# A change to a kernel

A Trainium2 kernel in Tile for eight cores. Each change is traced through the code before it is run; then its result is given, and at the end why.

## The inputs

From the reference program:

~~~python
kernel_name = 'mk_xattn_ffn_d1_seqx_r4_385b17'
~~~

The reference program's inputs, by name, type and shape, before any split over the cores:

~~~text
x: bfloat16 [8, 256, 256]
ctx_1024: bfloat16 [8, 256, 256]
L0_xattn_w_q: bfloat16 [256, 256]
L0_xattn_w_k: bfloat16 [256, 256]
L0_xattn_w_v: bfloat16 [256, 256]
L0_ffn_base_W: bfloat16 [256, 256]
L0_ffn_base_b: bfloat16 [256]
L0_ffn_disc_mu: bfloat16 [8, 256]
L0_ffn_disc_sigma: bfloat16 [8, 256]
L0_ffn_down_W: bfloat16 [8, 256, 64]
L0_ffn_down_b: bfloat16 [8, 64]
L0_ffn_up_W: bfloat16 [8, 64, 256]
L0_ffn_up_b: bfloat16 [8, 256]
L0_ffn_conv_W: bfloat16 [8, 256, 256]
L0_ffn_conv_b: bfloat16 [8, 256]
~~~

## The kernel

This version passes the check below.

~~~python
import concourse.bass as bass
import concourse.tile as tile
from concourse import mybir
from concourse.kernels.custom_comms.operand import get_peer_info
from concourse.libnrt import PhysicalAddress
from contextlib import ExitStack
BF = mybir.dt.bfloat16
F32 = mybir.dt.float32
ACTF = mybir.ActivationFunctionType
ALU = mybir.AluOpType
AX = mybir.AxisListType
ET = mybir.EngineType
ALL = ("core_a", "core_b", "hbm")
EPS = 1e-5
def input_shard_spec():
    return {
        "x": (ALL, None, None),
        "ctx_1024": (ALL, None, None),
        "L0_ffn_up_W": (ALL, None, None),
        "L0_ffn_up_b": (ALL, None),
        "L0_ffn_conv_W": (ALL, None, None),
        "L0_ffn_conv_b": (ALL, None),
    }
def kernel(tc, ins, outs):
    nc = tc.nc
    out = outs[0]
    ins = {k: a[tuple(slice(None) for _ in a.shape)] for k, a in ins.items()}
    x, ctx = ins["x"], ins["ctx_1024"]
    wq, wk, wv = ins["L0_xattn_w_q"], ins["L0_xattn_w_k"], ins["L0_xattn_w_v"]
    bw, bb = ins["L0_ffn_base_W"], ins["L0_ffn_base_b"]
    mu, sg = ins["L0_ffn_disc_mu"], ins["L0_ffn_disc_sigma"]
    dw, db = ins["L0_ffn_down_W"], ins["L0_ffn_down_b"]
    uw, ub = ins["L0_ffn_up_W"], ins["L0_ffn_up_b"]
    cw, cb = ins["L0_ffn_conv_W"], ins["L0_ffn_conv_b"]
    with ExitStack() as es:
        sb = es.enter_context(tc.tile_pool(name="sb", bufs=1))
        ps = es.enter_context(tc.tile_pool(name="ps", bufs=1, space=bass.MemoryType.PSUM))
        V, A, G, PE, SP = nc.vector, nc.scalar, nc.gpsimd, nc.tensor, nc.sync
        def T(shape, dt, name):
            return sb.tile(shape, dt, name=name)
        cnt = [0]
        def P(dt, tag):
            cnt[0] += 1
            return ps.tile([128, 512 if dt == F32 else 1024], dt, name=f"p{cnt[0]}_{tag}", tag=tag, bufs=1)
        def v2(p, n=256):
            return p[:, : 2 * n].rearrange("p (c n) -> p c n", c=2)
        x_sb = T([128, 2, 256], BF, "x_sb")
        ctx_sb = T([128, 2, 256], BF, "ctx_sb")
        wk_sb = T([128, 2, 256], BF, "wk_sb")
        wq_sb = T([128, 2, 256], BF, "wq_sb")
        wv_sb = T([128, 2, 256], BF, "wv_sb")
        bw_sb = T([128, 2, 256], BF, "bw_sb")
        cw_sb = T([128, 2, 256], BF, "cw_sb")
        uw_sb = T([128, 256], BF, "uw_sb")
        dw_sb = T([128, 2, 8, 64], BF, "dw_sb")
        mt_in = T([128, 256], BF, "mt_in")
        db_in = T([128, 128], BF, "db_in")
        b2_sb = T([128, 256], BF, "b2_sb")
        wt = T([128, 256], BF, "wt")
        ident = T([128, 128], BF, "ident")
        umask = T([128, 128], BF, "umask")
        onesf = T([128, 1], F32, "onesf")
        uwT = T([128, 2, 2, 64], BF, "uwT")
        halves = T([128, 2], F32, "halves")
        eps256 = T([128, 1], F32, "eps256")
        def rows(ap):
            return ap.rearrange("(c p) h -> p c h", p=128)
        def kdim(ap):
            return ap.rearrange("(p c) h -> p c h", c=2)
        with tc.manual_schedule(engines={ET.PE, ET.DVE, ET.Activation, ET.SP, ET.Pool}):
            V.memset(wt[:], 1.0)
            for t_ in (mt_in, db_in, b2_sb, uw_sb):
                V.memset(t_[:], 0.0)
            SP.dma_start(out=x_sb[:], in_=rows(x[0]))
            SP.dma_start(out=ctx_sb[:], in_=rows(ctx[0]))
            SP.dma_start(out=wk_sb[:], in_=kdim(wk))
            SP.dma_start(out=wq_sb[:], in_=kdim(wq))
            SP.dma_start(out=wv_sb[:], in_=kdim(wv))
            SP.dma_start(out=cw_sb[:], in_=rows(cw[0]))
            SP.dma_start(out=uw_sb[0:64, :], in_=uw[0])
            SP.dma_start(out=bw_sb[:], in_=rows(bw))
            for c in range(2):
                SP.dma_start(out=dw_sb[:, c], in_=dw.rearrange("e (p c) r -> c p e r", c=2)[c])
            par = A.partition_id() & 1
            A.preload_act_table_set("natural_log_exp_and_others")
            G.affine_select(
                out=ident[:], in_=wt[:, :128], compare_op=ALU.is_equal, fill=0.0, base=0,
                pattern=[[-1, 128]], channel_multiplier=1,
            )
            G.dma_start(out=mt_in[0:8, :], in_=mu)
            G.dma_start(out=mt_in[8:16, :], in_=sg)
            G.dma_start(out=mt_in[16:17, :], in_=ub)
            G.dma_start(out=db_in[0:4, :], in_=db.rearrange("(a b) r -> a (b r)", b=2))
            G.dma_start(out=b2_sb[0:1, :], in_=cb)
            G.dma_start(out=b2_sb[1:2, :], in_=bb.unsqueeze(0))
            V.memset(umask[:], 0.0)
            G.affine_select(
                out=umask[:], in_=umask[:], compare_op=ALU.is_ge, fill=-1e30, base=0,
                pattern=[[-1, 128]], channel_multiplier=1,
            )
            V.memset(onesf[:], 1.0)
            V.memset(eps256[:], EPS * 256)
            b_all = T([128, 8, 256], BF, "b_all")
            V.memset(halves[:], 0.0)
            V.memset(halves[0:64, 0:1], 1.0)
            V.memset(halves[64:128, 1:2], 1.0)
            V.memset(b_all[:], 0.0)
            warm = P(F32, "u0")
            def fill(n, w=None):
                w = warm if w is None else w
                for _ in range(n):
                    PE.matmul(w[:, :256], wt[:, :128], wt[:], start=True, stop=True)
            fill(10)
            st1 = T([128, 2, 6], F32, "st1")
            mv1 = T([128, 2, 2], F32, "mv1")
            xm = T([128, 1], F32, "xm")
            junk = T([128, 256], BF, "junk")
            xc = T([128, 2, 256], BF, "xc")
            A.activation(junk[:], x_sb[:, 1, :], ACTF.Copy, scale=1.0 / 256, accum_out=xm[:])
            V.bn_stats(st1[:, 0, :], x_sb[:, 0, :])
            V.bn_aggr(mv1[:, 0, :], st1[:, 0, :])
            V.tensor_scalar(out=xc[:, 1, :], in0=x_sb[:, 1, :], scalar1=xm[:], scalar2=None, op0=ALU.subtract)
            V.tensor_scalar(out=xc[:, 0, :], in0=x_sb[:, 0, :], scalar1=mv1[:, 0, 0:1], scalar2=None, op0=ALU.subtract)
            def tr(pt, src, rc):
                for c in range(2):
                    PE.transpose(
                        pt[:, c, rc * 128 : rc * 128 + 128],
                        src.rearrange("t (p c) -> t c p", c=2)[:, c, :],
                        ident[:],
                    )
            pc = [P(BF, "tp0"), P(BF, "sc0")]
            for c in range(2):
                for t in range(2):
                    PE.transpose(
                        pc[c][:, t * 128 : (t + 1) * 128],
                        ctx_sb[:, t, :].rearrange("t (p c) -> t c p", c=2)[:, c, :], ident[:],
                    )
            ctxT = T([128, 2, 256], BF, "ctxT")
            A.copy(ctxT[:, 0, :], pc[0][:, :256])
            V.tensor_copy(ctxT[:, 1, :], pc[1][:, :256])
            px = v2(P(BF, "tp1"))
            for t in (1, 0):
                tr(px, xc[:, t, :], t)
            xT = T([128, 2, 256], BF, "xT")
            V.tensor_copy(xT[:], px)
            V.bn_stats(st1[:, 1, :], x_sb[:, 1, :])
            V.bn_aggr(mv1[:, 1, :], st1[:, 1, :])
            pk = [P(F32, "mm0"), P(F32, "mm1")]
            kT = T([128, 2, 256], BF, "kT")
            for mc in range(2):
                for c in range(2):
                    PE.matmul(
                        pk[mc][:, :256], wk_sb[:, c, mc * 128 : (mc + 1) * 128], ctxT[:, c, :],
                        start=c == 0, stop=c == 1,
                    )
            A.copy(kT[:, 0, :], pk[0][:, :256])
            V.tensor_copy(kT[:, 1, :], pk[1][:, :256])
            qT = T([128, 2, 256], BF, "qT")
            ln1 = T([128, 2], F32, "ln1")
            rs1 = T([128, 2], F32, "rs1")
            for t in (0, 1):
                tt = slice(t * 128, (t + 1) * 128)
                pq = [P(F32, "sc0" if t else "u0"), P(F32, "sc1" if t else "u1")]
                for mc in range(2):
                    for c in range(2):
                        PE.matmul(
                            pq[mc][:, :128], wq_sb[:, c, mc * 128 : (mc + 1) * 128], xT[:, c, tt],
                            start=c == 0, stop=c == 1,
                        )
                for mc in range(2):
                    (V.tensor_copy if t else A.copy)(qT[:, mc, tt], pq[mc][:, :128])
            A.activation(ln1[:], mv1[:, :, 1], ACTF.Ln, bias=eps256[:], scale=256.0)
            A.activation(rs1[:], ln1[:], ACTF.Exp, scale=-0.5)
            pcw = v2(P(BF, "tp0"))
            for t in range(2):
                tr(pcw, cw_sb[:, t, :], t)
            cwT = T([128, 2, 256], BF, "cwT")
            A.copy(cwT[:], pcw)
            pu = v2(P(BF, "tp1"), 128)
            tr(pu, uw_sb[:], 0)
            A.copy(uwT[:], pu[:, :, :64].unsqueeze(2).to_broadcast([128, 2, 2, 64]))
            bwT = T([128, 2, 256], BF, "bwT")
            sc = [None, None]
            for t in (0, 1):
                n = 128 * (t + 1)
                s = P(F32, f"mm{t}")
                sc[t] = s
                if t:
                    for c in range(2):
                        PE.matmul(s[:, :128], qT[:, c, 128:], kT[:, c, :128], start=c == 0, stop=c == 1)
                PE.matmul(s[:, n - 128 : n], ident[:], umask[:], start=True, stop=False)
                for c in range(2):
                    PE.matmul(
                        s[:, n - 128 : n], qT[:, c, t * 128 : (t + 1) * 128], kT[:, c, n - 128 : n],
                        start=False, stop=c == 1,
                    )
            pv = v2(P(F32, "u1"))
            for mc in range(2):
                for c in range(2):
                    PE.matmul(
                        pv[:, mc, :], ctxT[:, c, mc * 128 : (mc + 1) * 128], wv_sb[:, c, :],
                        start=c == 0, stop=c == 1,
                    )
            pmisc = P(BF, "sc0")
            pm_ = pmisc[:, :256].rearrange("p (c r) -> p c r", c=2)
            pdb = pmisc[:, 256:384]
            tr(pm_, mt_in[:], 0)
            PE.transpose(pdb, db_in[:], ident[:])
            pdb = pdb[:, 0:4]
            v = T([128, 2, 256], BF, "v")
            ubT = T([128, 2], BF, "ubT")
            pmz = P(F32, "sc1")
            pbi = pmz[:, 256:]
            for c in range(2):
                PE.matmul(
                    pmz[:, :256], uwT[:, c].rearrange("p a r -> p (a r)"), cwT[:, c, :],
                    start=c == 0, stop=c == 1,
                )
            pbw = v2(P(BF, "tp0"))
            for t in range(2):
                tr(pbw, bw_sb[:, t, :], t)
            nm = T([128, 2], F32, "nm")
            nm2 = T([128, 2], F32, "nm2")
            rsum = T([128, 2], F32, "rsum")
            rinv = T([128, 2], F32, "rinv")
            erq = T([128, 2], F32, "erq")
            pr = T([128, 2, 256], BF, "pr")
            xr = T([128, 2, 256], BF, "xr")
            pT = T([128, 3, 128], BF, "pT")
            mtT = T([128, 2, 17], F32, "mtT")
            dbT = T([128, 4], F32, "dbT")
            mz = T([128, 256], BF, "mz")
            mb = T([1, 256], BF, "mb")
            for t in (0, 1):
                n = 128 * (t + 1)
                c1 = slice(t, t + 1)
                V.tensor_reduce(nm[:, c1], sc[t][:, :n], axis=AX.X, op=ALU.max, negate=True)
                V.tensor_mul(nm2[:, c1], nm[:, c1], rs1[:, c1])
                A.activation(
                    pr[:, t, :n], sc[t][:, :n], ACTF.Exp, bias=nm2[:, c1], scale=rs1[:, c1],
                    accum_out=rsum[:, c1],
                )
                if t == 0:
                    A.copy(ubT[:], pm_[:, :, 16])
            V.tensor_copy(v[:, 0, :], pv[:, 0, :])
            A.copy(v[:, 1, :], pv[:, 1, :])
            pp = [P(BF, "mm0"), P(BF, "tp1")]
            u = [P(F32, "u0"), P(F32, "u1")]
            def ptr(t):
                for s in range(t + 1):
                    PE.transpose(pp[t][:, s * 128 : (s + 1) * 128], pr[:, t, s * 128 : (s + 1) * 128], ident[:])
                V.tensor_copy(
                    pT[:, t : 2 * t + 1, :], pp[t][:, : 128 * (t + 1)].rearrange("p (s n) -> p s n", n=128)
                )
            def xrs(t):
                V.tensor_scalar(
                    out=xr[:, t, :], in0=x_sb[:, t, :], scalar1=rsum[:, t : t + 1], scalar2=None, op0=ALU.mult
                )
            def xrmm(t):
                PE.matmul(u[t][:, :256], ident[:], xr[:, t, :], start=True, stop=False)
            def pvmm(t):
                for s in range(t + 1):
                    PE.matmul(u[t][:, :256], pT[:, t + s, :], v[:, s, :], start=False, stop=s == t)
            xrs(0)
            ptr(0)
            PE.matmul(pbi[:, :256], wt[:, :128], b2_sb[:], start=True, stop=False)
            for c in range(2):
                PE.matmul(
                    pbi[:, :256], ubT[:, c : c + 1].to_broadcast([128, 128]), cwT[:, c, :],
                    start=False, stop=c == 1,
                )
            xrmm(0)
            xrs(1)
            ptr(1)
            pvmm(0)
            A.activation(mz[:], pmz[:, :256], ACTF.Copy, scale=halves[:, bass.ds(par, 1)])
            A.copy(mb[:], pbi[:1, :256])
            A.copy(mtT[:], pm_[:, :, :17])
            A.copy(dbT[:], pdb)
            xrmm(1)
            m_all = T([128, 8, 256], BF, "m_all")
            with tc.collective(replica_groups=[list(range(8))], shared_outs=[m_all[:], b_all[:1]], sems=2) as cc:
                rm, rb = cc.sems
                im = cc.remote_dma_broadcast_einops(m_all[:], mz[:], remote_sem=rm, repeat="R p f -> S p R f")
                ib = cc.remote_dma_broadcast_einops(b_all[:1], mb[:], remote_sem=rb, repeat="R p f -> S p R f")
                cc.wait_inc(rm, im, acquire=[m_all[:]])
                cc.wait_inc(rb, ib, acquire=[b_all[:1]])
            tb = T([128, 3, 2, 8], F32, "tb")
            sq = T([128, 2, 8], F32, "sq")
            iv = T([128, 2, 8], F32, "iv")
            mui = T([128, 2, 8], F32, "mui")
            st2 = T([128, 2, 6], F32, "st2")
            mv2 = T([128, 2, 2], F32, "mv2")
            ln2 = T([128, 2], F32, "ln2")
            rs2 = T([128, 2], F32, "rs2")
            z = T([128, 2, 256], BF, "z")
            zq = T([128, 2, 256], BF, "zq")
            zT = T([128, 2, 256], BF, "zT")
            x1 = T([128, 2, 256], F32, "x1")
            pl = P(F32, "sc1")[:1, :8]
            pz = [v2(P(BF, "sc0"), 128), v2(P(BF, "tp1"), 128)]
            fl = P(F32, "mm0")
            V.bn_stats(st2[:, 0, :], u[0][:, :256])
            pvmm(1)
            fill(9, fl)
            V.tensor_mul(sq[:], mtT[:, :, 8:16], mtT[:, :, 8:16])
            V.scalar_tensor_tensor(
                out=erq[:], in0=rsum[:], scalar=EPS, in1=rsum[:], op0=ALU.mult, op1=ALU.mult
            )
            V.bn_aggr(mv2[:, 0, :], st2[:, 0, :])
            V.bn_stats(st2[:, 1, :], u[1][:, :256])
            V.bn_aggr(mv2[:, 1, :], st2[:, 1, :])
            V.reciprocal(iv[:], sq[:])
            G.tensor_mul(mui[:], mtT[:, :, 0:8], iv[:])
            G.tensor_mul(tb[:, 2], mui[:], mtT[:, :, 0:8])
            G.tensor_single_scalar(tb[:, 2], tb[:, 2], -256.0, op=ALU.mult)
            G.tensor_single_scalar(tb[:, 0], mui[:], 2.0, op=ALU.mult)
            G.tensor_single_scalar(tb[:, 1], iv[:], -1.0, op=ALU.mult)
            for t in (0, 1):
                c1 = slice(t, t + 1)
                A.activation(ln2[:, c1], mv2[:, t, 1:2], ACTF.Ln, bias=erq[:, c1])
                A.activation(rs2[:, c1], ln2[:, c1], ACTF.Exp, scale=-0.5)
            for t in (0, 1):
                V.tensor_scalar(
                    out=z[:, t, :], in0=u[t][:, :256], scalar1=mv2[:, t, 0:1], scalar2=rs2[:, t : t + 1],
                    op0=ALU.subtract, op1=ALU.mult,
                )
            A.activation(zq[:, 0, :], z[:, 0, :], ACTF.Square)
            V.tensor_mul(zq[:, 1, :], z[:, 1, :], z[:, 1, :])
            V.reciprocal(rinv[:], rsum[:])
            for t in (0, 1):
                tr(pz[t], z[:, t, :], 0)
                A.copy(zT[:, :, t * 128 : (t + 1) * 128], pz[t])
                if t == 0:
                    for w in (m_all, b_all):
                        PE.matmul(fl[:, :1], wt[:, :128], w[:, 0, :1], start=True, stop=True)
            h = T([128, 4, 256], BF, "h")
            ph = [P(F32, g) for g in ("mm1", "mm0", "tp1")]
            py = [None, None]
            def base(t, tag):
                py[t] = P(F32, tag)
                for c in range(2):
                    PE.matmul(
                        py[t][:, :256], zT[:, c, t * 128 : (t + 1) * 128], bwT[:, c, :],
                        start=c == 0, stop=False,
                    )
            def down(a, t):
                tt = slice(t * 128, (t + 1) * 128)
                for c in range(2):
                    PE.matmul(
                        ph[a][:, tt],
                        dw_sb[:, c].rearrange("p e r -> p (e r)")[:, 128 * a : 128 * a + 128],
                        zT[:, c, tt], start=c == 0, stop=c == 1,
                    )
            def relu(a, eng):
                if eng is A:
                    A.activation(h[:, a, :], ph[a][:, :256], ACTF.Relu, bias=dbT[:, a : a + 1])
                else:
                    V.tensor_scalar(
                        out=h[:, a, :], in0=ph[a][:, :256], scalar1=dbT[:, a : a + 1], scalar2=0.0,
                        op0=ALU.add, op1=ALU.max,
                    )
            down(0, 0)
            pst = P(F32, "sc0")[:, :4].rearrange("p (s c) -> p s c", s=2)
            for c in range(2):
                for si, src in ((0, z), (1, zq)):
                    for t in (0, 1):
                        PE.matmul(
                            pst[:, si, c : c + 1],
                            src[:, t, :].rearrange("t (p c) -> t c p", c=2)[:, c, :],
                            wt[:, :1], start=t == 0, stop=t == 1,
                        )
            S = T([128, 2, 2], F32, "S")
            V.tensor_copy(S[:], pst)
            V.tensor_scalar(out=x1[:, 0, :], in0=u[0][:, :256], scalar1=rinv[:, 0:1], scalar2=None, op0=ALU.mult)
            A.copy(bwT[:], pbw)
            down(1, 0)
            down(0, 1)
            ph.append(P(F32, "sc0"))
            relu(0, A)
            for c in range(2):
                PE.matmul(pl, onesf[:], tb[:, 2, c, :], start=c == 0, stop=False)
            for c in range(2):
                for si in range(2):
                    PE.matmul(
                        pl, S[:, si, c : c + 1], tb[:, si, c, :], start=False, stop=(c == 1 and si == 1)
                    )
            for a_ in range(1, 4):
                if a_ >= 2:
                    down(a_, 0)
                down(a_, 1)
                if a_ < 3:
                    relu(a_, A)
            mx8 = T([1, 8], F32, "mx8")
            ix8 = T([1, 8], mybir.dt.uint32, "ix8")
            V.max(mx8[:], pl)
            V.max_index(ix8[:], mx8[:], pl)
            relu(3, V)
            base(0, "u0")
            A.activation(x1[:, 1, :], u[1][:, :256], ACTF.Copy, scale=rinv[:, 1:2])
            base(1, "tp0")
            e = PE.value_load(ix8[0:1, 0:1]) & 7
            o_sb = T([128, 2, 256], BF, "o_sb")
            for t in (0, 1):
                PE.matmul(
                    py[t][:, :256], wt[:, :128], b_all[:, bass.ds(e, 1), :], start=False, stop=False
                )
            for t in (0, 1):
                PE.matmul(
                    py[t][:, :256],
                    h[:].rearrange("p a n -> p (a n)")[:, bass.ds((e & 6) * 128 + t * 128, 128)],
                    m_all[:, bass.ds(e, 1), :],
                    start=False, stop=True,
                )
            for t in (0, 1):
                V.tensor_add(o_sb[:, t, :], py[t][:, :256], x1[:, t, :])
        gath = T([128, 8, 2, 256], BF, "gath")
        pieces = [(t, p) for t in (0, 1) for p in (0, 64)]
        with tc.collective(
            replica_groups=[list(range(8))], shared_outs=[gath[:]], sems=len(pieces)
        ) as cc:
            sems = cc.sems
            for arm in tc.SwitchCoreId([ET.Pool, ET.SP]):
                r = arm.logical % 8
                root = arm.logical - r
                def addr(lg):
                    return next(
                        PhysicalAddress(arm.pa.node_id, arm.pa.rid, p)
                        for p in range(8)
                        if PhysicalAddress(arm.pa.node_id, arm.pa.rid, p).to_logical() == lg
                    )
                if r:
                    info = get_peer_info(arm.pa, addr(root))
                    for i, (t, p) in enumerate(pieces):
                        cc.remote_dma(
                            gath[p : p + 64, r, t, :], o_sb[p : p + 64, t, :], remote_sem=sems[i],
                            pid=info.peer_pid, routing_id=info.peer_routing_id,
                            dma_engine_mask=info.peer_dma_mask,
                        )
                else:
                    total = 0
                    for q in range(1, 8):
                        total += bin(get_peer_info(addr(root + q), arm.pa).peer_dma_mask & 0xFFFF).count("1")
                    cc.wait_entry_barrier(synchronizes=[gath[:]])
                    for t in (0, 1):
                        SP.dma_start(out=out[0, t * 128 : (t + 1) * 128, :], in_=o_sb[:, t, :])
                    for i, (t, p) in enumerate(pieces):
                        cc.wait_inc(sems[i], total, acquire=[gath[p : p + 64, :, t, :]])
                        SP.dma_start(
                            out=out[1:8, t * 128 + p : t * 128 + p + 64, :].rearrange("q p d -> p q d"),
                            in_=gath[p : p + 64, 1:8, t, :],
                        )
~~~

## The check

Each version is built for the chip and then run in the instruction-level simulator with its race detector on. The run must end, and the outputs must be finite and agree with the reference within bounds. A version can fail by a data race, a semaphore race, a deadlock, NaN or inf, wrong values, a read of memory that it has not written, or a refusal by the build. The simulator fills memory that was never written with NaN and refuses most reads of bytes that still belong to an earlier tile. Tile gives a tile its slot at its first write; tiles of one tag take their slots in the order in which the code first writes them, while other ready work may be reordered; a deadlock over slots is found when the kernel is built. The race detector takes semaphore waits and drains, with what follows from them, as order. Queue order serves between TensorE's matmuls and transposes, except in the row-tile case below; on another engine it does not order a compute instruction's write after an earlier compute instruction's read, whatever the distance. It also counts as data races, when nothing orders them, two engines on one PSUM bank and 32-partition quadrant, reads included; two matmuls from different row tiles of one tiling mode into one bank and quadrant; and two Pool instructions in which different Q7 cores both read or both write the same 16 partitions, the cores being counted from each operand's start partition. A wait on an engine's compute instruction covers its earlier compute instructions. Most reads of SBUF or PSUM bytes last written under another tensor's name are refused, padding included.

## Change 1, to the kernel above

~~~diff
--- before.py
+++ after.py
@@ -208,7 +208,7 @@
             PE.transpose(pdb, db_in[:], ident[:])
             pdb = pdb[:, 0:4]
             v = T([128, 2, 256], BF, "v")
-            ubT = T([128, 2], BF, "ubT")
+            mtT = T([128, 2, 17], BF, "mtT")
             pmz = P(F32, "sc1")
             pbi = pmz[:, 256:]
             for c in range(2):
@@ -227,7 +227,6 @@
             pr = T([128, 2, 256], BF, "pr")
             xr = T([128, 2, 256], BF, "xr")
             pT = T([128, 3, 128], BF, "pT")
-            mtT = T([128, 2, 17], F32, "mtT")
             dbT = T([128, 4], F32, "dbT")
             mz = T([128, 256], BF, "mz")
             mb = T([1, 256], BF, "mb")
@@ -241,9 +240,14 @@
                     accum_out=rsum[:, c1],
                 )
                 if t == 0:
-                    A.copy(ubT[:], pm_[:, :, 16])
+                    A.copy(mtT[:], pm_[:, :, :17])
             V.tensor_copy(v[:, 0, :], pv[:, 0, :])
             A.copy(v[:, 1, :], pv[:, 1, :])
+            tb = T([128, 3, 2, 8], F32, "tb")
+            sq = T([128, 2, 8], F32, "sq")
+            iv = T([128, 2, 8], F32, "iv")
+            mui = T([128, 2, 8], F32, "mui")
+            G.tensor_mul(sq[:], mtT[:, :, 8:16], mtT[:, :, 8:16])
             pp = [P(BF, "mm0"), P(BF, "tp1")]
             u = [P(F32, "u0"), P(F32, "u1")]
             def ptr(t):
@@ -266,16 +270,21 @@
             PE.matmul(pbi[:, :256], wt[:, :128], b2_sb[:], start=True, stop=False)
             for c in range(2):
                 PE.matmul(
-                    pbi[:, :256], ubT[:, c : c + 1].to_broadcast([128, 128]), cwT[:, c, :],
+                    pbi[:, :256], mtT[:, c, 16:17].to_broadcast([128, 128]), cwT[:, c, :],
                     start=False, stop=c == 1,
                 )
             xrmm(0)
             xrs(1)
+            V.reciprocal(iv[:], sq[:])
+            G.tensor_mul(mui[:], mtT[:, :, 0:8], iv[:])
+            G.tensor_mul(tb[:, 2], mui[:], mtT[:, :, 0:8])
+            G.tensor_single_scalar(tb[:, 2], tb[:, 2], -256.0, op=ALU.mult)
+            G.tensor_single_scalar(tb[:, 0], mui[:], 2.0, op=ALU.mult)
+            G.tensor_single_scalar(tb[:, 1], iv[:], -1.0, op=ALU.mult)
             ptr(1)
             pvmm(0)
             A.activation(mz[:], pmz[:, :256], ACTF.Copy, scale=halves[:, bass.ds(par, 1)])
             A.copy(mb[:], pbi[:1, :256])
-            A.copy(mtT[:], pm_[:, :, :17])
             A.copy(dbT[:], pdb)
             xrmm(1)
             m_all = T([128, 8, 256], BF, "m_all")
@@ -285,10 +294,6 @@
                 ib = cc.remote_dma_broadcast_einops(b_all[:1], mb[:], remote_sem=rb, repeat="R p f -> S p R f")
                 cc.wait_inc(rm, im, acquire=[m_all[:]])
                 cc.wait_inc(rb, ib, acquire=[b_all[:1]])
-            tb = T([128, 3, 2, 8], F32, "tb")
-            sq = T([128, 2, 8], F32, "sq")
-            iv = T([128, 2, 8], F32, "iv")
-            mui = T([128, 2, 8], F32, "mui")
             st2 = T([128, 2, 6], F32, "st2")
             mv2 = T([128, 2, 2], F32, "mv2")
             ln2 = T([128, 2], F32, "ln2")
@@ -302,20 +307,15 @@
             fl = P(F32, "mm0")
             V.bn_stats(st2[:, 0, :], u[0][:, :256])
             pvmm(1)
-            fill(9, fl)
-            V.tensor_mul(sq[:], mtT[:, :, 8:16], mtT[:, :, 8:16])
+            fill(10, fl)
+            for c in range(2):
+                PE.matmul(pl, onesf[:], tb[:, 2, c, :], start=c == 0, stop=False)
             V.scalar_tensor_tensor(
                 out=erq[:], in0=rsum[:], scalar=EPS, in1=rsum[:], op0=ALU.mult, op1=ALU.mult
             )
             V.bn_aggr(mv2[:, 0, :], st2[:, 0, :])
             V.bn_stats(st2[:, 1, :], u[1][:, :256])
             V.bn_aggr(mv2[:, 1, :], st2[:, 1, :])
-            V.reciprocal(iv[:], sq[:])
-            G.tensor_mul(mui[:], mtT[:, :, 0:8], iv[:])
-            G.tensor_mul(tb[:, 2], mui[:], mtT[:, :, 0:8])
-            G.tensor_single_scalar(tb[:, 2], tb[:, 2], -256.0, op=ALU.mult)
-            G.tensor_single_scalar(tb[:, 0], mui[:], 2.0, op=ALU.mult)
-            G.tensor_single_scalar(tb[:, 1], iv[:], -1.0, op=ALU.mult)
             for t in (0, 1):
                 c1 = slice(t, t + 1)
                 A.activation(ln2[:, c1], mv2[:, t, 1:2], ACTF.Ln, bias=erq[:, c1])
@@ -331,14 +331,14 @@
             for t in (0, 1):
                 tr(pz[t], z[:, t, :], 0)
                 A.copy(zT[:, :, t * 128 : (t + 1) * 128], pz[t])
-                if t == 0:
-                    for w in (m_all, b_all):
-                        PE.matmul(fl[:, :1], wt[:, :128], w[:, 0, :1], start=True, stop=True)
             h = T([128, 4, 256], BF, "h")
             ph = [P(F32, g) for g in ("mm1", "mm0", "tp1")]
             py = [None, None]
             def base(t, tag):
                 py[t] = P(F32, tag)
+                if t == 0:
+                    for w in (m_all, b_all):
+                        PE.matmul(py[t][:, :1], wt[:, :128], w[:, 0, :1], start=True, stop=True)
                 for c in range(2):
                     PE.matmul(
                         py[t][:, :256], zT[:, c, t * 128 : (t + 1) * 128], bwT[:, c, :],
@@ -378,8 +378,6 @@
             down(0, 1)
             ph.append(P(F32, "sc0"))
             relu(0, A)
-            for c in range(2):
-                PE.matmul(pl, onesf[:], tb[:, 2, c, :], start=c == 0, stop=False)
             for c in range(2):
                 for si in range(2):
                     PE.matmul(
~~~

### Trace

1. The diff, hunk by hunk.
 - `ubT` [128,2] BF goes; `mtT` [128,2,17] is declared there as BF. It was F32.
 - The later F32 declaration of `mtT` goes.
 - At t == 0, `A.copy(mtT[:], pm_[:, :, :17])` replaces the one-column copy (tag sc0). `tb`, `sq`, `iv`, `mui` are declared earlier, and `sq` is computed on Pool.
 - The bias matmul reads `mtT[:, c, 16:17]`. `V.reciprocal(iv)` and five Pool operations move between `xrs(1)` and `ptr(1)`; the late `mtT` copy goes.
 - The old declarations after the collective go.
 - `fill(9, fl)` becomes `fill(10, fl)`; the two `pl` matmuls on `tb[:, 2]` (tag sc1) come right after it, and the old DVE/Pool block goes.
 - The two matmuls touching `m_all` and `b_all` move from `fl` (mm0) into `base`, onto `py[0]` (u0).
 - The old place of the `pl` start goes.

2. Does BF `mtT` lose values? The source is `pmisc = P(BF, "sc0")`, filled by transposing `mt_in`, itself BF. An F32 copy of those numbers held the same BF values. `sq`, `iv`, `mui` and `tb` stay F32, and the arithmetic inside the engines is on fp32. No rounding is added. Column 16 is `ub`, BF before as well.

3. Who writes the new reads of `mtT`? The copy reads rows 0..16 of each c block: for c=0 columns 0..16 of `pmisc`, for c=1 columns 128..144. `tr(pm_, mt_in[:], 0)` writes all 128 columns of both. `mt_in` was zeroed and rows 0..7, 8..15 and 16 loaded from `mu`, `sg` and `ub`. The full [128,2,17] of `mtT` is thus written before its first reader, `G.tensor_mul(sq...)`. Sigma occupies columns 8:16, exactly the divisor slice, so no zero padding enters the reciprocal.

4. Is `mtT[:, c, 16:17]` a legal stationary operand? Its element offsets are 16 and 33, or bytes 32 and 66, relative to the tile. Both are multiples of 2, and the Trainium skill's SBUF page asks only alignment to the element size. The broadcast has shape [128,128], as `ubT[:, c : c + 1]` had, and K=128 in both operands. The values match the old `ubT`.

5. Can Pool take the new `sq` product? `sq` and `mtT` both lie in SBUF, so the ban on PSUM for GpSimd is respected. Inputs are BF and the output F32; the second product mixes BF `mtT` with F32 `iv`. Elementwise operands convert through fp32. All operands start at partition 0, so each Q7 core stays on its own 16 partitions; no cross-core access arises.

6. The chain of dependencies is ACT copy → Pool `sq` → DVE `iv` → Pool `mui` → Pool `tb`. Could it wait in a circle? DVE meets `V.reciprocal(iv[:], sq[:])` after `xrs(1)`. Pool's `sq` needs only the ACT copy, which follows the exp of t=0. That exp needs `nm2` for t=0, issued on DVE long before. ACT's later exp for t=1 needs DVE's `nm2` for t=1, also before the reciprocal. PE's `ptr(1)` needs `pr` from ACT; DVE's copy of it comes after the reciprocal. Every edge points backward in the written order.

7. Are the Pool operations ordered among themselves and against others? `tb[:, 2]` is written from `mui` and `mtT`, then scaled by -256 in place; planes 0 and 1 are written afterwards. Each reader follows its producer in the code, so Tile records the dependency and supplies the wait. `sq`, `iv`, `mui` and `mtT` have one write each, leaving no later overwrite after a read.

8. PSUM sc0: does the early copy disturb the bank? `pmisc` also holds `pdb` at 256:384, read later by `A.copy(dbT[:], pdb)`. PE wrote all of `pmisc` before the copy in code order, and nothing writes sc0 until `pz[0]`. That first write must wait for the release of `pmisc`, whose last reader is the `dbT` copy. The bank has no overlapping user.

9. PSUM sc1: the `pl` group now opens early. Tag order is `pq[1]` at t=1, then `pmz`, then `pl`. The first `pl` matmul follows the ACT reads `mz` and `mb`, which end the use of `pmz`; the slot wait points backward. The start flag is on c=0, and c=1 adds.
 Could a later first matmul clear its bits? The PSUM page says such a clear covers one bank and the written quadrants. Between the start and the `S` matmuls, writers use `pz` on sc0/tp1, `ph` on mm1/mm0/tp1/sc0, and `pst` on sc0. None is sc1. The four final matmuls add two planes for c=0 and two for c=1, stopping on the last; the total is six as before.

10. Does early `pl` read finished data? `tb[:, 2]` gets both its multiply and its -256 scaling earlier in the text than the matmul, so PE waits on the second. `onesf` was set near the beginning. Planes 0 and 1 are read only later with `S`. Both operands are F32, as in the removed copy of the same lines.

11. `fill(10, fl)`: one more dummy matmul into mm0. The previous tile there is `pp[0]`, read by DVE in `ptr(0)`; the next is `ph[1]`, first written by `down(1, 0)` after all fills. `fl` has no reader, and its values reach nothing.

12. The moved touch of `m_all` and `b_all`. In `base(0, "u0")`, `py[0]` takes the slot of `u[0]`. The readers of `u[0]` are `bn_stats`, the `z` operation and the DVE `x1[:, 0]` line, all before `base(0)`. The first dummy writes `py[0][:, :1]`, then the second, then the c=0 base matmul has start=True and overwrites 0..255. So the dummy sum in column 0 is discarded. The same engine with full row tiles is served by queue order.

13. Are the received bytes still awaited? Between the old and new places, `down`, `pst` and `pl` matmuls read no `m_all` or `b_all`. The dynamic reads at `bass.ds(e, 1)` come after `base(1)`. `m_all[:, 0, :1]` comes from the broadcast of `mz`; `b_all` has memset on 128 partitions and broadcast on partition 0. The tracked read therefore still follows `cc.wait_inc` before any use.

14. Semaphores and space: the collective's `sems=2`, counts and acquires are untouched, as is the gather. SBUF shrinks by the 4-byte payload of `ubT` and by half of `mtT`'s payload, before padding. No PSUM tag is added.

15. No fault emerges. The riskiest new access is the dummy write into `py[0]` on u0, closed by `start=c == 0` in `base` and by the earlier readers of `u[0]`; next comes the long-open `pl`, closed by no other user of sc1. The forecast is that the version passes, with slight doubt over mixed dtypes on Pool.

Verdict before the run: it passes the check (chance of passing: 88 in 100).

### Result

The version passed the check.

## Why change 1 passed

A near version deadlocked:

~~~text
concourse.bass_interp.DeadlockException: Deadlock detected!
Tile p28_mm0_374 (needed by I-391, InstMatmult from kernel.py::347) is waiting for a slot of tag 'mm0' of pool 'ps' (bufs=1); all of that tag's slots are held by p26_mm0_337.
If the tiles on a line above must be live at the same time, raise bufs= for their tag or give some of them another tag.
Core 0, ins I-392, InstMatmult from kernel.py::347 deadlocked waiting for instruction I-391, InstMatmult from kernel.py::347 to start in instruction I-392
Core 0, ins I-393, InstMatmult from kernel.py::347 deadlocked waiting for instruction I-392, InstMatmult from kernel.py::347 to start in instruction I-393
[cut]
~~~

From that version to this one:

~~~diff
--- before.py
+++ after.py
@@ -337,4 +337,7 @@
             def base(t, tag):
                 py[t] = P(F32, tag)
+                if t == 0:
+                    for w in (m_all, b_all):
+                        PE.matmul(py[t][:, :1], wt[:, :128], w[:, 0, :1], start=True, stop=True)
                 for c in range(2):
                     PE.matmul(
@@ -392,6 +395,4 @@
             V.max_index(ix8[:], mx8[:], pl)
             relu(3, V)
-            for w in (m_all, b_all):
-                PE.matmul(fl[:, :1], wt[:, :128], w[:, 0, :1], start=True, stop=True)
             base(0, "u0")
             A.activation(x1[:, 1, :], u[1][:, :256], ACTF.Copy, scale=rinv[:, 1:2])
~~~

The place most easily broken is the pair of one-column matmuls that touch `m_all` and `b_all`. They read broadcast data, and they write a PSUM tile whose tag has one slot.

In the near version they wrote `fl[:, :1]`, tag `mm0`, after `relu(3, V)`. By then `ph`, declared as `("mm1", "mm0", "tp1")`, had already put a newer `mm0` tile to work: `down(1, 0)` and `down(1, 1)` write `ph[1]`. The late matmuls kept `fl` alive past the first write of `ph[1]`, while `ph[1]` needed the slot `fl` held. The message says this: a `mm0` tile waits, and "all of that tag's slots are held by p26_mm0_337". Counting the calls of `P`, p28 is `ph[1]` and p26 is `fl`.

In this version the pair writes `py[t][:, :1]` on `u0`, inside `base` at `t == 0`. The last use of `fl` is now `fill(10, fl)`, before `down(1, 0)`. The earlier `u0` tile, `u[0]`, has its last reader, the `x1[:, 0, :]` line, before `base(0, "u0")`. The next matmul, with `start=c == 0`, overwrites column 0, so the dummy product is discarded.

On a chip. No chip run of this version is shown, and a pass in the simulator leaves that open.

The trace in hindsight. The forecast was right. Steps 11 and 12 decided it: `fl` ends at the fills before `down(1, 0)`, and `u[0]` has no reader after `base(0)`. The result settles the doubt in step 15 over mixed dtypes on Pool.

Step 9 counts right: two matmuls from `tb[:, 2]` and four from `S` make six. One detail in it is false: between the start of `pl` and the `S` matmuls, `ph` is written only on `mm1` and `mm0`, since `down(2, 0)` and everything on `ph[2]` and `ph[3]` come after them. None of these tags is `sc1`, so its conclusion stands.

Step 6 stands: both `nm2` products come before the reciprocal in DVE's written order.

To carry over. When a use of a PSUM tile moves later in a pool with `bufs=1` per tag, check that its new place still precedes the first write of the next tile of that tag, and that the tile it now writes takes over a slot whose last reader came earlier.
